# A change to a kernel

A Trainium2 kernel in raw Bass. Each change is traced through the code before it is run; then its result is given, and at the end why.

## The inputs

From the reference program:

~~~python
kernel_name = 'mk_prb_d2_jaxref_r8_09b2d6'
~~~

The reference program's inputs, by name, type and shape:

~~~text
L0_attn_x: float32 [8, 512, 128]
L0_attn_norm_w: float32 [128]
L0_attn_Wq: float32 [128, 128]
L0_attn_Wk: float32 [128, 128]
L0_attn_Wv: float32 [128, 128]
L0_attn_Wqf: float32 [8, 16]
L0_attn_Wkf: float32 [8, 16]
L0_attn_Wout: float32 [256, 128]
L0_ffn_w1_w: float32 [512, 128]
L0_ffn_w1_s: float32 [512]
L0_ffn_w2_w: float32 [512, 128]
L0_ffn_w2_s: float32 [512]
L0_ffn_h1_w: float32 [512, 512]
L0_ffn_h1_s: float32 [512]
L0_ffn_h2_w: float32 [512, 512]
L0_ffn_h2_s: float32 [512]
L0_ffn_w3_w: float32 [128, 512]
L0_ffn_w3_s: float32 [128]
L1_attn_Wq: float32 [128, 128]
L1_attn_bq: float32 [128]
L1_attn_Wk: float32 [128, 128]
L1_attn_bk: float32 [128]
L1_attn_Wv: float32 [128, 128]
L1_attn_bv: float32 [128]
L1_attn_Wo: float32 [128, 128]
L1_attn_bo: float32 [128]
L1_attn_ln_gamma: float32 [128]
L1_attn_ln_beta: float32 [128]
L1_ffn_Wg: float32 [8, 128]
L1_ffn_W1: float32 [8, 128, 512]
L1_ffn_b1: float32 [8, 512]
L1_ffn_W2: float32 [8, 512, 128]
L1_ffn_b2: float32 [8, 128]
~~~

## The kernel

This version passes the check below. Parts that the changes do not touch are left out, as marked.

~~~python
from contextlib import ExitStack
import math
import concourse.bass as bass
from concourse import mybir
F32 = mybir.dt.float32
F32R = mybir.dt.float32r
BF16 = mybir.dt.bfloat16
I32 = mybir.dt.int32
U32 = mybir.dt.uint32
ALU = mybir.AluOpType
ACT = mybir.ActivationFunctionType
AX_X = mybir.AxisListType.X
P = 128
NB, T = 8, 512
FIRST, LAST = 0, NB - 1
NT = T // P
H, D = 16, 8
G, HG = 4, 4
ROWS = 32
SG, SH = H // 2, 2
# ... lines 21 to 23 left out
SLOTS_Q, SLOTS_K = ((0, 3, 1), (3, 5, 1), (5, 6, 1)), ((1, 6, 2), (0, 5, 4), (2, 3, 1))
ONE_PAIR = 1.0 + 0x3F80 / 2 ** 23
FC = 4
E = 8
WIN = 64
WQ = P + WIN
LIN, CAUSAL, SLIDE = range(3)
# ... lines 31 to 40 left out
LOW = 2 * NT * WQ
SENT, FETCHED, PLACED = 3 * 16, SH * 16, 2 * SH * 16
# ... lines 43 to 52 left out
FULL = -(-((NB - 1) * T - E * (P - 1)) // P)
REST = TILES - FULL
# ... lines 55 to 83 stand in the diff
    units, a = [], 0
    def score(a):
        n = a % PAIRS
        if a < PAIRS:
            return [LIN_UNITS[n]] + ([f"rows{LIN}_{LIN_TURN[n]}"] if n in LIN_TURN else [])
        return ([CAUSAL_UNITS[n]] if before else []) + ([f"rows{LIN}_1"] if n == 15 else []) +\
            ([f"cols{LIN}"] if n == 21 else []) + ([f"rows{CAUSAL}_{CAUSAL_TURN[n]}"] if before and n in CAUSAL_TURN else []) +\
            (["slide_max"] if n == turned_at(before) else [])
    for d, (kind, n) in enumerate(maxima(before)):
# ... lines 93 to 96 left out
        units += [(SMAX_UNITS if kind == "smax" else CMAX_UNITS)[n]]
# ... lines 98 to 104 left out
def slide_order(before, this, after):
    units = []
    for n in range(len(SLIDE_UNITS)):
# ... lines 108 to 110 left out
        units += ["q1", "k1"] if n == 8 and after else []
        units += [f"rows{CAUSAL}_1"] if n == 10 and before else []
        units += ["qm1"] if n == 10 and after else []
        units += [f"cols{CAUSAL}"] if n == 13 and before else []
        units += [f"{which}{c}" for c in range(FC) for which in ("gate", "up")] if n == GATES_AT and after else []
# ... lines 116 to 134 stand in the diff
    return ROUTED + (AT_MAXIMA - ROUTED) * (n + 1) // PAIRS
LISTED, LISTED_REST = {3: 0, 7: 1, 10: 2}, {3: 0, 8: 1, 13: 2}
def tail_order():
    units = ["prefix"]
    def score(n):
        return [CAUSAL_UNITS[n]] + ([f"rows{CAUSAL}_{CAUSAL_TURN[n]}"] if n in CAUSAL_TURN else [])
    for n in range(PAIRS):
        units += [CMAX_UNITS[n]] + (["gatesT"] if n == 15 else []) + (["causal_max0"] if n == HALF else [])
    units += ["causal_max1"]
    for n in range(PAIRS):
        units += score(n)
    return units + [f"rows{CAUSAL}_1", f"cols{CAUSAL}", "mixed_causal"]
PARTS = {"opening": (False, False, True), "first": (False, True, True), "steady": (True, True, True), "last": (True, True, False),
         "tail": (True, False, False)}
TIMES = {"opening": 1, "first": 1, "steady": NB - 2, "last": 1, "tail": 1}
BANKS = 7
# ... lines 151 to 156 left out
def places_of(part, units):
    at, done, place, ring = 0, [0] * BANKS, {}, BANKS
    over = -len(units) % BANKS
    passed = {"hT1": over} if units[0] == "hT1" else dict.fromkeys(("h1_1", "h1_2", "h1_3", "h2_0", "h2_1", "h2_2")[:over], 1) if "h1_1" in units else {}
    for unit in units:
        if part == "tail" or (part, unit) == ("last", f"rows{SLIDE}_1"):
            ring = TAIL_BANKS
        at += passed.get(unit, 0)
        place[unit] = at % ring, done[at % ring]
        done[at % ring] += 1
        at += 1
    return place
PLACE = {part: places_of(part, units) for part, units in UNITS.items()}
def units_in(part, bank):
    return sum(at == bank for at, _ in PLACE[part].values())
def units_before(part, bank):
    done = 0
    for other in PARTS:
        if other == part:
            return done
        done += units_in(other, bank) * TIMES[other]
SHAPES = {
    "x": (NB, T, P), "wq": (P, P), "wqT": (P, P), "wk": (P, P), "wv": (P, P), "wqfT": (16, P), "wkfT": (16, P),
    "wout": (2, P, P), "norm_w": (P, 1),
    "w1T": (P, T), "w2T": (P, T), "h1T": (T, T), "h2T": (T, T), "w3T": (T, P),
    "s1": (P, FC), "s2": (P, FC), "sh1": (P, FC), "sh2": (P, FC), "s3": (P,),
# ... lines 183 to 188 left out
def build(nc, dram, out):
    with ExitStack() as ctx:
# ... lines 191 to 194 left out
        wq, wk, wv, wqm = (sb(n, [P, P]) for n in ("wq_s", "wk_s", "wv_s", "wqm_s"))
# ... lines 196 to 202 left out
        s1, s2, sh1, sh2 = (sb(n + "_s", [P, FC]) for n in ("s1", "s2", "sh1", "sh2"))
# ... lines 204 to 210 left out
        earlier = sb("earlier_s", [P, E * E])
# ... lines 212 to 249 left out
        hidden_c = [probs[:, 2 + c // 3, T * (c % 3):T * (c % 3 + 1)] for c in range(FC)]
        spare = sb("spare", [P, T // 2])
        masked = [x.bitcast(BF16)[:, T * n:T * (n + 1)]
# ... lines 253 to 261 left out
        wqT, blocks, bdm = (probs[:, 0, P * n:P * (n + 1)] for n in range(3))
        causal_f, slide_f = x1[:, 0, :], x1[:, 1:3, :].rearrange("p a n -> p (a n)")[:, 0:WQ]
        s3 = y[:, 0, :]
        wqfT, wkfT = (probs[0:16, 1, P * n:P * (n + 1)] for n in range(2))
        bank = [pb(f"bank{i}") for i in range(BANKS)]
# ... lines 267 to 295 left out
        S = {name: ctx.enter_context(nc.semaphore(name)) for name in counts}
        def due(name, sequence, count):
            (b, ahead), each = sequence, counts[name]
            return b * each + (ahead * each + count)
# ... lines 300 to 315 left out
        def bank_of(run, unit):
            return bank[PLACE[run[0]][unit][0]]
# ... lines 318 to 337 left out
        def slots_view(name, n):
            first, behind, step = (SLOTS_K if name in ("k1", "k2") else SLOTS_Q)[n]
            return by_slot(name)[:, first:behind:step, :]
        def slots_src(name, n):
            first, behind, step = (SLOTS_K if name in ("k1", "k2") else SLOTS_Q)[n]
            return parts_of[name][n].unsqueeze(1).to_broadcast([P, len(range(first, behind, step)), T])
        @block.sync
        def _(sp):
# ... lines 346 to 375 left out
            def send(sequence, name, n):
                sem = ("high", "mid", "low")[n]
                sp.wait_ge(S[f"{sem}_{name}"], due(f"{sem}_{name}", sequence, 1))
                sp.dma_start(slots_view(name, n), slots_src(name, n)).then_inc(S[f"sent_{name}"], 16)
# ... lines 380 to 389 left out
            def fetch_sent(sequence, name):
                sp.wait_ge(S[f"sent_{name}"], due(f"sent_{name}", sequence, SENT))
                fetch(name)
# ... lines 393 to 402 left out
            def store(run, result_of):
                sp.wait_ge(taken_sem(run, "mixed_causal"), taken_at(run, "mixed_causal"))
                sp.dma_start(out_v[result_of], y[:, :, :]).then_inc(S["stored"], 16)
# ... lines 406 to 410 left out
            def body(run, before, this, after):
# ... lines 412 to 416 left out
                if this:
                    place_max(run, "slide_max", mrow_s, Q1, "placed_s")
# ... lines 419 to 446 stand in the diff
                    if before:
                        sp.wait_ge(S["heads_out1"], due("heads_out1", (b, -1), G))
                    if after:
                        if part == "first":
                            sp.wait_ge(S["keys2_cleared"], 1)
                        sp.wait_ge(S["sent_k2"], due("sent_k2", (b, 0), SENT))
                        fetch("k2", LOWER)
                        fetch_sent((b, 0), "q2")
                        fetch("k2", UPPER, "upper")
                    else:
                        load_tiles(XB, XB + 2)
                        for name in ("k2", "q2"):
                            sp.wait_ge(S[f"sent_{name}"], due(f"sent_{name}", (b, 0), SENT))
                        for half, sem in ((LOWER, "slots"), (UPPER, "upper")):
                            fetch("k2", half, sem)
                            fetch("q2", half, sem)
# ... lines 463 to 488 left out
            def load_experts():
                done = ("steady", LAST - 1)
                sp.wait_ge(full_sem(done, "h1_3"), full_at(done, "h1_3"))
# ... lines 492 to 512 left out
        def _(pe):
# ... lines 514 to 538 left out
            def dense_low(run, unit, layer, c, terms=range(3 * FC)):
                w, w_low, x, x_low = layer
                to = bank_of(run, unit) if terms[0] else to_bank(run, unit)
# ... lines 542 to 546 left out
            def scores_into(run, unit, parts):
                to = to_bank(run, unit)
                for at, left, right in parts:
                    mm = pe.matmul(to[:, at:at + right.shape[1]], left, right, start=True, stop=True, skip_group_check=True)
                mm.then_inc(full_sem(run, unit), 1)
# ... lines 552 to 559 stand in the diff
            def causal_max(run, n):
                def part(h, j, at):
                    return at, q_part(Q2, h, P * j, P), K2b[:, h, 0:P * (j + 1)]
                p, u = n // 5, n % 5
                h = 2 * p + u // 2
                if u == 4:
                    parts = [part(2 * p, 1, 0), part(2 * p + 1, 1, 256)]
                else:
                    parts = [part(h, 2, 0), part(h, 0, 384)] if u % 2 else [part(h, 3, 0)]
                scores_into(run, CMAX_UNITS[n], parts)
            def tri_scores(run, units, keys, buf, n):
                def part(h, j, at):
                    return at, keys[:, h, P * j:P * (j + 1)], q_part(buf, h, P * j, TRI_N[j])
                p, u = n // 5, n % 5
                h = 2 * p + u // 2
                if u == 4:
                    parts = [part(2 * p, 2, 0), part(2 * p + 1, 2, 256)]
                else:
                    parts = [part(h, 1, 0), part(h, 3, 384)] if u % 2 else [part(h, 0, 0)]
                scores_into(run, units[n], parts)
            def slide_scores(run, n):
                h, parts = n // 2, []
# ... lines 582 to 584 left out
            def weigh(sequence, kind, g, other=None):
# ... lines 586 to 589 left out
                else:
                    pe.wait_ge(S[f"masked{kind}"], due(f"masked{kind}", sequence, 2 * g + 2))
                if g == 2:
                    pe.wait_ge(S[f"heads_copied{kind}"], due(f"heads_copied{kind}", sequence, 1))
                elif g == 0 and other:
                    pe.wait_ge(S[f"heads_copied{other[0]}"], due(f"heads_copied{other[0]}", other[1], G // 2))
# ... lines 596 to 615 left out
            def causal(run, sequence, n):
                if run[0] == "tail" and n == HALF:
                    pe.wait_ge(S["placed_last"], PLACED)
                elif n % HALF == 0:
                    pe.wait_ge(S["placed_c"], due("placed_c", sequence, PLACED * (n // HALF + 1)))
                tri_scores(run, CAUSAL_UNITS, K2b, Q2, n)
            def mix_causal(run):
                wait_taken(run, f"cols{CAUSAL}")
# ... lines 624 to 629 left out
            def mix_first(run):
                for kind in (LIN, SLIDE):
                    wait_taken(run, f"cols{kind}")
# ... lines 633 to 657 left out
            def pairs_stage(run, before):
# ... lines 659 to 666 left out
                def beside_causal(n):
# ... lines 668 to 679 left out
                    if n == turned_at(before):
                        turn_max(run, "slide_max", mx_s[:, :], SMAX_UNITS[-1])
                pe.wait_ge(S["slots_k1"], due("slots_k1", now, FETCHED))
                pe.wait_ge(S["upper_k1"], due("upper_k1", now, FETCHED))
                pe.wait_ge(S["slots_qm1"], due("slots_qm1", now, 16))
                a = 0
                for d, (kind, n) in enumerate(maxima(before)):
                    while a < scores_by(before, d):
                        linear(a) if a < PAIRS else beside_causal(a - PAIRS)
                        a += 1
                    if d == third_at(before):
# ... lines 691 to 698 stand in the diff
                    if (kind, n) == ("cmax", HALF):
                        pe.wait_ge(S["upper_k2"], due("upper_k2", previous, FETCHED))
                    slide_max(run, n) if kind == "smax" else causal_max(run, n)
# ... lines 702 to 707 left out
                while a < 2 * PAIRS:
                    beside_causal(a - PAIRS)
                    a += 1
            def slide_stage(run, before, this, after):
                _, b = run
                now, nxt, previous = (b, 0), (b, 1), (b, -1)
                if this:
                    pe.wait_ge(S["placed_s"], due("placed_s", now, PLACED))
                for n in range(len(SLIDE_UNITS)):
                    if this:
                        slide_scores(run, n)
                    if n == 4 and after:
                        pe.wait_ge(S["hrow1"], due("hrow1", nxt, 1))
                        turn(run, "hT1", lambda t: hrow[:, t, :])
                    if n == 7 and after:
                        pe.wait_ge(S["xn1"], due("xn1", nxt, 1))
# ... lines 724 to 732 left out
                    if n == 10 and after:
                        if not this:
                            pe.wait_ge(S["setup_done"], 1)
                        project(run, "qm1", wqm[:, :], hT[:, :])
                    if n in SLIDE_WEIGH and this:
                        weigh(now, SLIDE, SLIDE_WEIGH[n], (CAUSAL, previous) if before else (LIN, now))
# ... lines 739 to 746 left out
                            project(run, f"up{c}", w2T[:, c * P:(c + 1) * P], xnT[:, :])
                    if n == 18 and before:
# ... lines 749 to 754 stand in the diff
                    wait_taken(run, f"up{c}")
                whole = h1T_whole, h2T_whole
                dense(run, "h1_0", whole[0], hidden_a, 0)
                dense(run, "h1_1", whole[0], hidden_a, 1)
                project_rows(run, "v1", hT, wv[:, :])
                dense(run, "h1_2", whole[0], hidden_a, 2)
                dense(run, "h1_3", whole[0], hidden_a, 3)
                for c in range(FC):
                    wait_taken(run, f"h1_{c}")
# ... lines 764 to 769 stand in the diff
                layer1, layer2 = (h1T, low_h1, high_a, parts_a), (h2T, low_h2, high_b, parts_b)
                if after:
# ... lines 772 to 775 left out
                    project_rows(run, "v1", hT, wv[:, :])
                    pe.wait_ge(S["a_low"], due("a_low", now, FC))
                    dense_low(run, "h1_0", layer1, 0, range(2 * FC, 3 * FC))
# ... lines 779 to 801 stand in the diff
                    run_tiles(0, MIXED)
                pe.wait_ge(S["hrow2"], due("hrow2", now, 1))
# ... lines 804 to 809 stand in the diff
                if not after:
                    run_tiles(MIXED, QUERIED)
                pe.wait_ge(S["xn2"], due("xn2", now, 1))
                turn(run, "xnT2", lambda t: xn[:, t, :])
                project_rows(run, "v2", hT, wv1[:, :])
                if after:
                    dense_low(run, "h2_3", layer2, 3)
                wait_taken(run, "xnT2")
                project_rows(run, "logits", xnT, wgT[:, :], E)
                if not after:
                    run_tiles(QUERIED, ROUTED)
            def tail_stage(run):
# ... lines 822 to 824 left out
                for n in range(PAIRS):
                    if n == 0:
                        pe.wait_ge(S["slots_k2"], due("slots_k2", previous, FETCHED))
                        pe.wait_ge(S["slots_q2"], due("slots_q2", previous, 16))
                    if n == HALF:
                        pe.wait_ge(S["upper_k2"], due("upper_k2", previous, FETCHED))
# ... lines 831 to 875 left out
            def begin_tiles(run):
                for at in range(TAIL_BANKS, BANKS):
# ... lines 878 to 881 left out
            def run_tiles(first, behind):
                for i in range(first, behind):
                    if i + 2 < K2 * TILES:
                        tile_turn(i + 2)
                    if i + 1 < K2 * TILES:
                        tile_in(i + 1)
                    tile_back(i)
            pe.wait_ge(S["setup_weights"], 16 * SETUP_LOADS)
            pe.matmul(bank[BANKS - 2][:, 0:P], wqfT, wkfT, start=True, stop=True).then_inc(S["setup_pe"], 1)
            pe.wait_ge(S["setup_dve"], 1)
            pe.matmul(bank[BANKS - 2][:, P:2 * P], wqT, bdm, start=True, stop=True).then_inc(S["setup_pe"], 1)
            pe.wait_ge(S["first_weights"], 16 * FIRST_LOADS)
            slide_stage(("opening", -1), False, False, True)
            first_dense(("opening", -1))
            pairs_stage(("first", FIRST), False)
# ... lines 897 to 909 left out
        def _(act):
# ... lines 911 to 918 left out
            def probs_from(run, unit, to, func, scale, bias, n=512):
                act.wait_ge(full_sem(run, unit), full_at(run, unit))
                bank = bank_of(run, unit)[:, 0:n]
                if len(to.shape) == 3:
                    bank = bank.rearrange("p (a n) -> p a n", a=2)
                return act.activation(to, bank, func, scale=scale, bias=bias).then_inc(taken_sem(run, unit), 1)
# ... lines 925 to 930 left out
            def tri_unit(run, units, slot, n, func, scale, bias):
                half, u = n % 5 // 2, n % 5
# ... lines 933 to 937 left out
            def copy_heads(sequence, kind, pair):
                act.wait_ge(S[f"heads_out{kind}"], due(f"heads_out{kind}", sequence, 2 * pair + 2))
                act.activation(ot[:, :], heads[:, :], ACT.Identity).then_inc(S[f"heads_copied{kind}"], 1)
            def gelu(run, unit, to, scale):
                evacuate(run, unit, to, ACT.Gelu, scale=scale).then_inc(taken_sem(run, unit), 1)
# ... lines 943 to 972 left out
            def slide_stage(run, before, this, after):
                _, b = run
                now, nxt, previous = (b, 0), (b, 1), (b, -1)
# ... lines 976 to 1001 left out
            def dense_stage(run, this, after):
                part, b = run
                now = (b, 0)
                if after:
# ... lines 1006 to 1010 left out
                    for c in range(FC):
# ... lines 1012 to 1022 stand in the diff
                    evacuate(run, "hT2", hT[:, :], ACT.Identity, scale=gamma[:, 0:1], bias=beta[:, 0:1]).then_inc(taken_sem(run, "hT2"), 1)
# ... lines 1024 to 1029 stand in the diff
                    act.wait_ge(S["high_q2"], due("high_q2", now, 1))
                    act.dma_start(slots_view("q2", 0), slots_src("q2", 0)).then_inc(S["sent_q2"], 16)
# ... lines 1032 to 1039 stand in the diff
                        run_tiles(MIXED, ROUTED)
                if after:
                    if not this:
                        gelu(run, "h2_2", hidden_c[2], sh2[:, 2:3])
                    gelu(run, "h2_3", hidden_c[3], sh2[:, 3:4])
# ... lines 1045 to 1085 left out
        def _(pool):
            def mask_tri(run, sequence, kind, units, p):
# ... lines 1088 to 1095 left out
                pool.affine_select(out=last, in_=last, compare_op=ALU.is_ge, fill=0.0, base=0,
                                   pattern=[[0, 2], [1, P]], channel_multiplier=-1).then_inc(S[f"masked{kind}"], 1)
# ... lines 1098 to 1143 left out
            def split_rest(sequence, names):
                for name in names:
                    pool.wait_ge(S[f"rest_{name}"], due(f"rest_{name}", sequence, 1))
                    pool.tensor_copy(parts_of[name][1], rest_of[name]).then_inc(S[f"mid_{name}"], 1)
                for name in names:
                    pool.wait_ge(S[f"mid_{name}"], due(f"mid_{name}", sequence, 1))
                    pool.tensor_tensor(parts_of[name][2], rest_of[name], parts_of[name][1], ALU.subtract).then_inc(S[f"low_{name}"], 1)
            def wait_whole(last):
                opening = ("opening", -1)
                pool.wait_ge(full_sem(opening, last), full_at(opening, last))
# ... lines 1154 to 1182 left out
            def body(run, before, this, after):
                _, b = run
                now, nxt, previous = (b, 0), (b, 1), (b, -1)
                for p in range(H // 2):
                    mask_tri(run, now, LIN, LIN_UNITS, p)
                    if before and p >= 2:
                        send_row(previous, p - 2)
# ... lines 1190 to 1196 stand in the diff
                        if p < 2:
                            send_row(previous, H // 2 - 2 + p)
                for p in range(H // 2):
# ... lines 1200 to 1207 stand in the diff
                    pool.wait_ge(S["stored"], due("stored", now, 0))
                pool.tensor_tensor(y[:, :, :], x1[:, :, :], bo1[:, :].unsqueeze(1).to_broadcast([P, NT, P]), ALU.add)\
# ... lines 1210 to 1257 left out
            pool.tensor_tensor(w3T[:, :, :], w3T[:, :, :], s3.unsqueeze(1).to_broadcast([P, FC, P]), ALU.mult).then_inc(S["w3_scaled"], 1)
            send_after()
            wait_whole("h1_3")
# ... lines 1261 to 1278 left out
        def _(dve):
# ... lines 1280 to 1298 left out
            def first_stats(sequence):
                dve.wait_ge(S["x_loaded"], due("x_loaded", sequence, 16))
                stats(sequence, 1, x_in, EPS_RMS)
            def take(run, unit, to, view=lambda x: x[:, :]):
                dve.wait_ge(full_sem(run, unit), full_at(run, unit))
                dve.tensor_copy(to, view(bank_of(run, unit))).then_inc(taken_sem(run, unit), 1)
            def split_rest(run, sequence, name, bias=None):
                high, rest = parts_of[name][0], rest_of[name]
                dve.wait_ge(S[f"high_{name}"], due(f"high_{name}", sequence, 1))
                if bias is None:
                    ins = dve.tensor_tensor(rest, bank_of(run, name)[:, :], high, ALU.subtract)
                else:
                    ins = dve.scalar_tensor_tensor(out=rest, in0=bank_of(run, name)[:, :], scalar=bias, in1=high, op0=ALU.add, op1=ALU.subtract)
                ins.then_inc(taken_sem(run, name), 1)
                dve.wait_ge(taken_sem(run, name), taken_at(run, name))
                dve.sem_inc(S[f"rest_{name}"], 1)
# ... lines 1315 to 1317 left out
            def take_v1(run):
                dve.wait_ge(full_sem(run, "v1"), full_at(run, "v1"))
                to, heads_in = V1.rearrange("p t a i c -> p (t a) i c"), bank_of(run, "v1")[:, :].rearrange("p (n b i d) -> p n b i d", b=2, i=HG, d=D)
                for b in range(2):
                    first = (D + 1) * (b + 1)
                    last = dve.tensor_copy(to[:, :, :, first:first + D], heads_in[:, :, b])
                last.then_inc(taken_sem(run, "v1"), 1)
            def take_v2(run):
                dve.wait_ge(full_sem(run, "v2"), full_at(run, "v2"))
                heads_in = bank_of(run, "v2")[:, :].rearrange("p (t g i d) -> p t g i d", t=NT, g=G, d=D)
                bias = bv1[:, :].rearrange("p (g i d) -> p g i d", g=G, d=D)
                for g in range(G):
                    first = (D + 1) * (g % 2 + 1)
# ... lines 1331 to 1349 stand in the diff
                def to_of(h, j):
# ... lines 1351 to 1355 left out
                if u == 4:
                    parts = [part(2 * p, 1, 0), part(2 * p + 1, 1, 256)]
                else:
                    parts = [part(h, 2, 0), part(h, 0, 384)] if u % 2 else [part(h, 3, 0)]
                row_max(run, CMAX_UNITS[n], parts)
            def negate_max(run, unit, mrow, sem, sequence, nth):
                dve.wait_ge(full_sem(run, unit), full_at(run, unit))
                top = bank_of(run, unit)[0:mrow.shape[0], 0:P]
                dve.tensor_scalar(mrow[:, 0, :], top, -1.0, None, ALU.mult).then_inc(S[sem], 1)
# ... lines 1365 to 1367 left out
            def copy_heads(sequence, kind, pair):
                dve.wait_ge(S[f"heads_out{kind}"], due(f"heads_out{kind}", sequence, 2 * pair + 2))
                dve.tensor_copy(ot[:, :], heads[:, :]).then_inc(S[f"heads_copied{kind}"], 1)
# ... lines 1371 to 1393 left out
            def shift_logits(run, now):
                dve.wait_ge(taken_sem(run, "logits"), taken_at(run, "logits"))
# ... lines 1396 to 1420 left out
            def weigh_experts(now):
# ... lines 1422 to 1426 left out
                dve.tensor_tensor(gates[:, :, :], exs[:, :, :], rsum[:, :].unsqueeze(2).to_broadcast([P, NT, E]), ALU.mult).then_inc(S["gated"], 1)
# ... lines 1428 to 1522 left out
            def gate(run, c, to):
                dve.wait_ge(taken_sem(run, f"gate{c}"), taken_at(run, f"gate{c}"))
                dve.wait_ge(full_sem(run, f"up{c}"), full_at(run, f"up{c}"))
                dve.scalar_tensor_tensor(out=to, in0=bank_of(run, f"up{c}")[:, :], scalar=s2[:, c:c + 1],
                                         in1=hidden_a[c], op0=ALU.mult, op1=ALU.mult).then_inc(taken_sem(run, f"up{c}"), 1)
# ... lines 1528 to 1530 left out
            def low_hidden(run, now, c):
                dve.wait_ge(S["b_high"], due("b_high", now, c + 1))
                dve.wait_ge(taken_sem(run, f"h1_{c}"), taken_at(run, f"h1_{c}"))
                dve.tensor_tensor(parts_b[c], whole_b[:, c, :], high_b[c].bitcast(F32), ALU.subtract).then_inc(S["b_low"], 1)
            def take_gates(run):
                take(run, "gatesT", gatesT[0:E, :], lambda x: x[0:E, :])
            def pairs_stage(run, before, after):
                _, b = run
                now, previous = (b, 0), (b, -1)
                def beside_scores(a):
                    n = a % PAIRS
                    if a in LIN_TURN:
                        divide_rows(run, now, LIN, LIN_TURN[a])
                    if a == PAIRS + 15:
# ... lines 1545 to 1547 left out
                    if a == PAIRS + 21:
                        take(run, f"cols{LIN}", attnT[:, LIN, :])
                    if a >= PAIRS and n in CAUSAL_TURN and before:
# ... lines 1551 to 1558 stand in the diff
                        beside_scores(a)
                        a += 1
                    if d == third_at(before):
# ... lines 1562 to 1564 left out
                        dve.tensor_tensor(xs[:, :, :], bank_of(run, "third_layer")[:, :].rearrange("p (t n) -> p t n", n=P), xa[:, :, :], ALU.add)\
                            .then_inc(taken_sem(run, "third_layer"), 1)
                    slide_max(run, n) if kind == "smax" else causal_max(run, n)
# ... lines 1568 to 1578 left out
            def slide_stage(run, before, this, after):
                _, b = run
                now, nxt, previous = (b, 0), (b, 1), (b, -1)
                if before and after:
                    normalize(nxt, 1, x_in)
                for n in range(len(SLIDE_UNITS)):
# ... lines 1585 to 1607 left out
                    if n == 26 and this:
                        divide_rows(run, now, SLIDE, 0)
# ... lines 1610 to 1615 left out
                if this:
                    mask_middle(run, H // 2 - 1)
            def dense_stage(run, this, after):
# ... lines 1619 to 1645 stand in the diff
                        for i in range(2):
# ... lines 1647 to 1652 stand in the diff
                    split_rest(run, now, "q2", bq1[:, 0:1])
                    split_low(now, "k2")
                    split_low(now, "q2")
                    if not after:
                        run_tiles(MIXED, QUERIED)
                    take(run, "xnT2", xnT[:, :])
                    take_v2(run)
                    take(run, "logits", lg[:, :, :], lambda x: x[:, 0:NT * E].rearrange("p (t e) -> p t e", e=E))
# ... lines 1661 to 1664 left out
            def tail_stage(run):
# ... lines 1666 to 1692 left out
                take(run, f"cols{CAUSAL}", attnT[:, CAUSAL, :])
# ... lines 1694 to 1696 left out
            def run_tiles(first, behind):
                for i in range(first + 2, min(behind + 2, K2 * TILES)):
                    stage_tile(i)
                    take_xT(i)
            first_stats((0, 0))
            dve.memset(heads[:, :], 0.0)
            dve.memset(mx_c[:, :], 0.0)
            dve.memset(mx_s[:, :], 0.0)
            dve.wait_ge(S["setup_weights"], 16 * SETUP_LOADS)
            dve.wait_ge(S["setup_pe"], 1)
            dve.tensor_tensor(bdm, bank[BANKS - 2][:, 0:P], blocks, ALU.mult).then_inc(S["setup_dve"], 1)
            normalize((0, 0), 1, x_in)
            dve.wait_ge(S["setup_pe"], 2)
            dve.tensor_copy(wqm[:, :], bank[BANKS - 2][:, P:2 * P]).then_inc(S["setup_done"], 1)
            dve.memset(K1[:, 0:H // 2, :].bitcast(F32), 0.0).then_inc(S["keys1_cleared"], 1)
            slide_stage(("opening", -1), False, False, True)
            dense_stage(("opening", -1), False, True)
            dve.wait_ge(S["gate_weights"], 16 * GATE_LOADS)
            dve.wait_ge(S["cleared"], 1)
            dve.tensor_copy(causal_neg[:, T - P:T], causal_f)
# ... lines 1717 to 1722 stand in the diff
            dense_stage(("first", FIRST), True, True)
            for b in range(1, LAST):
# ... lines 1725 to 1731 left out
def lay_out(i):
# ... lines 1733 to 1742 left out
    return {
        "x": c(i["L0_attn_x"]), "wq": c(i["L0_attn_Wq"]), "wqT": c(np.transpose(i["L0_attn_Wq"])), "wk": c(i["L0_attn_Wk"]),
        "wv": c(i["L0_attn_Wv"]), "wqfT": c(np.tile(np.transpose(i["L0_attn_Wqf"]), (1, H))),
        "wkfT": c(np.tile(np.transpose(i["L0_attn_Wkf"]), (1, H))), "wout": c(np.reshape(i["L0_attn_Wout"], (2, P, P))),
# ... lines 1747 to 1770 left out
~~~

## The check

Each version is built for the chip and then run in the instruction-level simulator with its race detector on. The run must end, and the outputs must be finite and agree with the reference within bounds. A version can fail by a data race, a semaphore race, a deadlock, NaN or inf, wrong values, a read of memory that it has not written, or a refusal by the build. The simulator fills memory that was never written with NaN and refuses most reads of bytes that still belong to an earlier tile.

## Change 1, to the kernel above

~~~diff
--- before.py
+++ after.py
@@ -55,29 +55,35 @@
 READY = K2 * FULL
 def tri_units(tag):
     return [f"{tag}{u}" for p in range(H // 2) for u in (f"{2 * p}a", f"{2 * p}b", f"{2 * p + 1}a", f"{2 * p + 1}b", f"_{p}")]
+def slide_unit(n):
+    return "ab"[n % 2], n // 2
 def slide_units(tag):
-    return [f"{tag}{h}{u}" for h in range(H) for u in "ab"]
+    return [tag + "{}{}".format(*slide_unit(n)) for n in range(2 * H)]
 GROUP = 10
 PAIRS = G * GROUP
 LIN_UNITS, CMAX_UNITS, CAUSAL_UNITS = tri_units("lin"), tri_units("cmax"), tri_units("causal")
 SMAX_UNITS, SLIDE_UNITS = slide_units("smax"), slide_units("slide")
 HALF = PAIRS // 2
-AHEAD, LEAD = 12, 8
+EARLY, AHEAD, LEAD = 10, 8, 10
 def maxima(before):
-    sliding = [("smax", n) for n in range(len(SMAX_UNITS))]
+    sliding = [("smax", n) for n in range(EARLY, len(SMAX_UNITS))]
     return sliding[:AHEAD] + [("cmax", n) for n in range(PAIRS)] + sliding[AHEAD:] if before else sliding
+SCORED = AHEAD + PAIRS + 10
 def scores_by(before, d):
     if not before:
-        return 8 + (PAIRS - 8) * d // (len(SMAX_UNITS) - 1)
-    return LEAD * d // AHEAD if d < AHEAD else LEAD + 61 * (d + 1 - AHEAD) // 60
+        return 8 + (PAIRS - 8) * d // (len(SMAX_UNITS) - EARLY - 1)
+    if d < AHEAD:
+        return LEAD * d // AHEAD
+    return min(LEAD + (PAIRS + HALF - LEAD) * (d - AHEAD) // (SCORED - AHEAD), 2 * PAIRS)
 def third_at(before):
-    return 8 if before else 0
+    return 4 if before else 0
 def turned_by(d):
     return {AHEAD + HALF + 2: 0, AHEAD + PAIRS + 2: 1}.get(d)
 LIN_WEIGH, LIN_TURN = {16: 0, 26: 1, 36: 2}, {33: 0}
 CAUSAL_WEIGH, CAUSAL_TURN = {16: 0, 26: 1, 36: 2}, {33: 0}
 GATES_AT = len(SLIDE_UNITS) // 2 - 1
 SLIDE_WEIGH, SLIDE_TURN = {12: 0, 20: 1}, {25: 0}
+STATS_AT = 24
 def turned_at(before):
     return 31 if before else 0
 def pairs_order(before):
@@ -116,19 +122,28 @@
         units += ["mixed_causal"] if n == 18 and before else []
         units += [f"rows{SLIDE}_{SLIDE_TURN[n]}"] if n in SLIDE_TURN and this else []
     return units
+EARLY_AT = {"h1_1": (0, 0), "h1_2": (0, 2), "h1_3": (2, 4), "cols": (4, 6), "h2_0": (6, 8), "h2_1": (8, 10), "h2_2": (10, 10)}
 def dense_order(this, after):
+    def early(behind):
+        return [SMAX_UNITS[n] for n in range(*EARLY_AT[behind])] if after else []
     units = (["h1_0", "v1"] if this else ["h1_0"]) if after else []
-    units += (["h1_1", "h1_2"] if this else ["h1_1", "v1", "h1_2"]) if after else []
+    units += (["h1_1"] + early("h1_1") + ["h1_2"] + early("h1_2") if this else ["h1_1", "v1", "h1_2"]) if after else []
     units += [f"rows{SLIDE}_1"] if this else []
     units += ["h1_3"] if after else []
+    units += early("h1_3") if this else []
     units += [f"cols{SLIDE}"] if this else []
+    units += early("cols") if this else []
     units += ["h2_0"] if after else []
+    units += early("h2_0") if this else []
     units += ["mixed_first"] if this else []
     units += ["h2_1"] if after else []
+    units += early("h2_1") if this else []
     units += ["h2_2"] if after else []
-    units += ["hT2", "k2", "q2", "xnT2", "v2"] if this else []
+    units += ["hT2"] if this else []
+    units += early("h2_2") if this else []
+    units += ["k2", "q2", "xnT2", "v2"] if this else []
     units += ["h2_3"] if after else []
-    units += ["logits"] if this else []
+    units += ["logits"] if this else SMAX_UNITS[:EARLY] if after else []
     return units
 MIXED, QUERIED, ROUTED, AT_MAXIMA = 2, 3, 8, 37
 def tiles_by(n):
@@ -419,28 +434,27 @@
                 if after:
                     for name in ("q1", "k1", "qm1"):
                         send((b, 1), name, 0)
-                if before and this:
-                    store(run, b - 1)
                 if this and after:
                     load_x((b, 1), (b + 2) & (NB - 1))
                 if after:
-                    for n in (1, 2):
-                        for name in ("q1", "k1", "qm1"):
-                            send((b, 1), name, n)
+                    for name, n in (("q1", 1), ("k1", 1), ("q1", 2), ("k1", 2), ("qm1", 1), ("qm1", 2)):
+                        send((b, 1), name, n)
+                if before and this:
+                    store(run, b - 1)
                 if not after:
                     sp.wait_ge(S["lists_ready"], 1)
                     sp.wait_ge(S["rows_sent"], due("rows_sent", (b, 0), 0))
                     load_tiles(0, XB)
                 if after:
+                    sp.wait_ge(S["sent_k1"], due("sent_k1", (b, 1), SENT))
+                    fetch_sent((b, 1), "qm1")
                     if this:
                         sp.wait_ge(taken_sem(run, SLIDE_UNITS[-1]), taken_at(run, SLIDE_UNITS[-1]))
                     if part == "opening":
                         sp.wait_ge(S["keys1_cleared"], 2)
-                    sp.wait_ge(S["sent_k1"], due("sent_k1", (b, 1), SENT))
                     fetch("k1", LOWER)
-                    fetch_sent((b, 1), "qm1")
+                    fetch_sent((b, 1), "q1")
                     fetch("k1", UPPER, "upper")
-                    fetch_sent((b, 1), "q1")
                 if this:
                     for n in range(3):
                         send((b, 0), "k2", n)
@@ -552,8 +566,8 @@
             def q_part(buf, h, a, n):
                 return buf[:, h // SH, a:a + n]
             def slide_max(run, n):
-                h, parts = n // 2, []
-                for j in (2 * (n % 2), 2 * (n % 2) + 1):
+                (half, h), parts = slide_unit(n), []
+                for j in (0, 1) if half == "a" else (2, 3):
                     first = 0 if j == 0 else P * j - WIN
                     parts.append((WQ * (j % 2), q_part(Q1, h, P * j, P), K1[:, h, first:P * (j + 1)]))
                 scores_into(run, SMAX_UNITS[n], parts)
@@ -691,8 +705,6 @@
                         if not before:
                             pe.wait_ge(S["w3_scaled"], 1)
                         third_layer(run)
-                    if (kind, n) == ("smax", 0):
-                        pe.wait_ge(S["slots_q1"], due("slots_q1", now, 16))
                     if (kind, n) == ("cmax", 0):
                         pe.wait_ge(S["slots_k2"], due("slots_k2", previous, FETCHED))
                         pe.wait_ge(S["slots_q2"], due("slots_q2", previous, 16))
@@ -749,6 +761,9 @@
                         mix_causal(run)
                     if n in SLIDE_TURN and this:
                         turn_heads(run, now, SLIDE, SLIDE_TURN[n])
+            def wait_slide_slots(sequence):
+                pe.wait_ge(S["slots_k1"], due("slots_k1", sequence, FETCHED))
+                pe.wait_ge(S["slots_q1"], due("slots_q1", sequence, 16))
             def first_dense(run):
                 pe.wait_ge(S["h1_weights"], 16 * HIDDEN_LOADS)
                 for c in range(FC):
@@ -764,6 +779,14 @@
                 pe.wait_ge(S["h2_weights"], 16 * HIDDEN_LOADS)
                 for c in range(FC):
                     dense(run, f"h2_{c}", whole[1], hidden_b, c)
+                wait_slide_slots((run[1], 1))
+                for n in range(EARLY):
+                    slide_max(run, n)
+            def early(run, behind):
+                for n in range(*EARLY_AT[behind]):
+                    if n == 0:
+                        wait_slide_slots((run[1], 1))
+                    slide_max(run, n)
             def dense_stage(run, after):
                 part, b = run
                 now = (b, 0)
@@ -779,23 +802,29 @@
                 weigh(now, SLIDE, 2)
                 if after:
                     dense_low(run, "h1_1", layer1, 1)
+                    early(run, "h1_1")
                 weigh(now, SLIDE, 3)
                 if after:
                     dense_low(run, "h1_2", layer1, 2)
+                    early(run, "h1_2")
                 turn_heads(run, now, SLIDE, 1)
                 if after:
                     dense_low(run, "h1_3", layer1, 3)
+                    early(run, "h1_3")
                 turn_attn(run, SLIDE)
                 if after:
+                    early(run, "cols")
                     for c in range(FC):
                         pe.wait_ge(S["b_high"], due("b_high", now, c + 1))
                         dense_low(run, "h2_0", layer2, 0, range(c, c + 1))
                     dense_low(run, "h2_0", layer2, 0, range(FC, 2 * FC))
                     pe.wait_ge(S["b_low"], due("b_low", now, FC))
                     dense_low(run, "h2_0", layer2, 0, range(2 * FC, 3 * FC))
+                    early(run, "h2_0")
                 mix_first(run)
                 if after:
                     dense_low(run, "h2_1", layer2, 1)
+                    early(run, "h2_1")
                     dense_low(run, "h2_2", layer2, 2, range(9))
                 else:
                     begin_tiles(run)
@@ -804,6 +833,7 @@
                 turn(run, "hT2", lambda t: hrow[:, t, :])
                 if after:
                     dense_low(run, "h2_2", layer2, 2, range(9, 3 * FC))
+                    early(run, "h2_2")
                 wait_taken(run, "hT2")
                 project(run, "k2", wk1[:, :], hT[:, :])
                 project(run, "q2", wq1[:, :], hT[:, :])
@@ -1012,11 +1042,14 @@
                         if this:
                             evacuate(run, f"h1_{c}", high_b[c], ACT.Gelu, scale=sh1[:, c:c + 1]).then_inc(S["b_high"], 1)
                         gelu(run, f"h1_{c}", whole_b[:, c, :] if this else hidden_b[c], sh1[:, c:c + 1])
+                        if c == 1 and this:
+                            copy_heads(now, SLIDE, 1)
                     if this:
                         act.wait_ge(S["heads_out2"], due("heads_out2", now, G))
                     for c in range(2):
                         gelu(run, f"h2_{c}", hidden_c[c], sh2[:, c:c + 1])
                 if this and not after:
+                    copy_heads(now, SLIDE, 1)
                     tile_gelu(0)
                     run_tiles(0, MIXED)
                 if this:
@@ -1024,6 +1057,8 @@
                     if after:
                         act.wait_ge(S["sent_q1"], due("sent_q1", (b, 1), SENT))
                         act.wait_ge(S["sent_qm1"], due("sent_qm1", (b, 1), SENT))
+                    if after:
+                        gelu(run, "h2_2", hidden_c[2], sh2[:, 2:3])
                     split_high(run, now, "k2", bk1[:, 0:1])
                     split_high(run, now, "q2", bq1[:, 0:1])
                     split_mid(now, "k2")
@@ -1032,8 +1067,6 @@
                     split_mid(now, "q2")
                     act.wait_ge(S["mid_q2"], due("mid_q2", now, 1))
                     act.dma_start(slots_view("q2", 1), slots_src("q2", 1)).then_inc(S["sent_q2"], 16)
-                    if after:
-                        gelu(run, "h2_2", hidden_c[2], sh2[:, 2:3])
                     act.wait_ge(S["low_q2"], due("low_q2", now, 1))
                     act.dma_start(slots_view("q2", 2), slots_src("q2", 2)).then_inc(S["sent_q2"], 16)
                     if not after:
@@ -1190,7 +1223,7 @@
                     if not before:
                         beside_masks(p)
                 for p in range(H // 2):
-                    if p == 7 and after:
+                    if p == 6 and after:
                         power(nxt, 1)
                     if before:
                         mask_tri(run, previous, CAUSAL, CAUSAL_UNITS, p)
@@ -1200,8 +1233,10 @@
                     mask_slide(run, p)
                     if p == 1 and after:
                         add_input(nxt)
-                if after:
-                    split_rest(nxt, ("q1", "k1", "qm1"))
+                    if p == 3 and after:
+                        split_rest(nxt, ("q1", "k1"))
+                    if p == 4 and after:
+                        split_rest(nxt, ("qm1",))
                 power(now, 2)
                 pool.wait_ge(S["x1_ready"], due("x1_ready", now, 1))
                 if before:
@@ -1331,19 +1366,19 @@
                     last = dve.tensor_tensor(V2[:, :, g // 2, :, first:first + D], heads_in[:, :, g],
                                              bias[:, g].unsqueeze(1).to_broadcast([P, NT, HG, D]), ALU.add)
                 last.then_inc(taken_sem(run, "v2"), 1)
-            def row_max(run, unit, parts):
+            def row_max(run, unit, parts, in_place=False):
                 dve.wait_ge(full_sem(run, unit), full_at(run, unit))
-                beside = masked[PLACE[run[0]][unit][0]]
+                beside = bank_of(run, unit) if in_place else masked[PLACE[run[0]][unit][0]]
                 for to, at, mask in parts:
                     n = mask.shape[1]
                     last = dve.tensor_tensor_reduce(beside[:, at:at + n], bank_of(run, unit)[:, at:at + n], mask, 1.0, NEG, ALU.add, ALU.max, to)
                 last.then_inc(taken_sem(run, unit), 1)
             def slide_max(run, n):
-                h = n // 2
+                half, h = slide_unit(n)
                 def part(j, at):
                     to = (h % SH) * SG * NT + (h // SH) * NT + j
                     return mx_s[:, to:to + 1], at, slide_neg[:, WIN if j == 0 else 0:WQ]
-                row_max(run, SMAX_UNITS[n], [part(2, 0), part(3, WQ)] if n % 2 else [part(0, 0), part(1, WQ)])
+                row_max(run, SMAX_UNITS[n], [part(2, 0), part(3, WQ)] if half == "b" else [part(0, 0), part(1, WQ)], n < EARLY)
             def causal_max(run, n):
                 def part(h, j, at):
                     return to_of(h, j), at, causal_neg[:, T - P * (j + 1):T]
@@ -1551,8 +1586,8 @@
                         divide_rows(run, previous, CAUSAL, CAUSAL_TURN[n])
                     if a == PAIRS + turned_at(before):
                         negate_max(run, "slide_max", mrow_s, "negated_s", now, 1)
-                        if after:
-                            first_stats((b, 1))
+                    if a == PAIRS + STATS_AT and after:
+                        first_stats((b, 1))
                 a = 0
                 for d, (kind, n) in enumerate(maxima(before)):
                     while a < scores_by(before, d):
@@ -1619,27 +1654,36 @@
                 _, b = run
                 now, nxt = (b, 0), (b, 1)
                 low = this and after
+                def early(behind):
+                    for n in range(*EARLY_AT[behind]):
+                        slide_max(run, n)
+                if after and not this:
+                    take_v1(run)
                 if this:
                     if low:
                         low_hidden(run, now, 0)
-                    copy_heads(now, SLIDE, 1)
-                if after:
-                    take_v1(run)
-                if this:
-                    if low:
                         low_hidden(run, now, 1)
+                        early("h1_1")
+                        dve.wait_ge(S["heads_out2"], due("heads_out2", now, G))
+                        take_v1(run)
+                        low_hidden(run, now, 2)
+                        early("h1_2")
                     divide_rows(run, now, SLIDE, 1)
                     if low:
-                        low_hidden(run, now, 2)
+                        early("h1_3")
+                        low_hidden(run, now, 3)
                     take(run, f"cols{SLIDE}", attnT[:, SLIDE, :])
                     if low:
-                        low_hidden(run, now, 3)
+                        early("cols")
+                        early("h2_0")
                     dve.wait_ge(full_sem(run, "mixed_first"), full_at(run, "mixed_first"))
                     dve.tensor_tensor(x1[:, :, :], bank_of(run, "mixed_first")[:, :].rearrange("p (t n) -> p t n", n=P), xs[:, :, :], ALU.add)\
                         .then_inc(taken_sem(run, "mixed_first"), 1)
                     dve.wait_ge(taken_sem(run, "mixed_first"), taken_at(run, "mixed_first"))
                     dve.sem_inc(S["x1_ready"], 1)
                     stats(now, 2, x1, EPS_LN)
+                    if low:
+                        early("h2_1")
                     if not after:
                         for i in range(2):
                             stage_tile(i)
@@ -1647,6 +1691,8 @@
                             take_xT(i)
                         run_tiles(0, MIXED - 1)
                     normalize(now, 2, x1)
+                    if low:
+                        early("h2_2")
                     if not after:
                         run_tiles(MIXED - 1, MIXED)
                     split_rest(run, now, "k2", bk1[:, 0:1])
@@ -1717,6 +1763,8 @@
             dve.tensor_scalar(slide_top[:, :], slide_f[:, WIN:P], -1.0, HUGE, ALU.is_ge, ALU.mult)
             dve.tensor_copy(slide_neg[:, :], slide_f).then_inc(S["masks_ready"], 1)
             dve.wait_ge(S["masks_ready"], 1)
+            for n in range(EARLY):
+                slide_max(("opening", -1), n)
             dve.wait_ge(S["later_weights"], 16 * LATER_LOADS)
             pairs_stage(("first", FIRST), False, True)
             slide_stage(("first", FIRST), *PARTS["first"])
~~~

### Trace

1. Hunks in order.
- Constants: new `slide_unit`; names become `smaxa0`; `EARLY, AHEAD, LEAD = 10, 8, 10`; `maxima` drops smax 0..9; new `scores_by`; `third_at` 4; `STATS_AT = 24`.
- `dense_order`: smax 0..9 go into the dense stages by `EARLY_AT`, or to the end of the opening; bank places move.
- SP: sends reordered, `store` later; `fetch_sent(qm1)` moved above the wait on `SLIDE_UNITS[-1]`; q1 fetched before upper k1.
- PE `slide_max` uses `slide_unit`.
- PE `pairs_stage` loses the `slots_q1` wait.
- PE gains `wait_slide_slots` (`slots_k1`, `slots_q1`) and `early`, called in `first_dense` and `dense_stage`.
- ACT takes over `copy_heads(now, SLIDE, 1)` (`ot`, `heads`, `heads_copied2`); gelu `h2_2` moves before `split_high`.
- Pool: `power(nxt, 1)` at p 6; `split_rest` at p 3 and p 4.
- DVE: `row_max` in place in PSUM for n < 10; `first_stats` at `PAIRS + 24`; `dense_stage` reordered; ten `slide_max` in the opening (`mx_s`).

2. Unit mapping. `slide_unit(n)` gives half `"ab"[n % 2]` and head `n // 2`, as before. PE and DVE pick j in (0, 1) for "a" and (2, 3) for "b". The printed lookups go by index.

3. Does the PE order match the list? With `this and after` the list reads h1_0, v1, h1_1, h1_2, s0, s1, rows, h1_3, s2, s3, cols, s4, s5, h2_0, s6, s7, mixed_first, h2_1, s8, s9, h2_2, hT2, k2. PE issues the same; h2_2 opens with `range(9)` and its last terms use `bank_of`. In the opening, s0..s9 follow h2_3 in the list, on PE and on DVE. `passed` still pads to a multiple of 7.

4. `scores_by`. `SCORED` = 8 + 40 + 10 = 58, so the slope is 50/50. With `before` there are 22 + 40 = 62 entries: d = 7 gives 8, d = 8 gives 10, d = 38 gives 40, d = 61 gives 63. The closing `while` finishes to 80. Causal scores start at d = 39, after `turned_by` at d = 30. Index n = 20 needs scores_by ≥ 61, so d = 59, after the second turn at d = 50. The last smax, at d = 61, precedes `slide_max` at a = 71. Without `before`, d = 21 gives 8 + 32·21/21 = 40, so all linear scores come first.

5. `STATS_AT`. a = 64 is reached in the closing loop, once per stage, provided DVE's left-out loop also runs to 80. `first_stats` waits on `x_loaded`, whose load is issued earlier, in the steady parts in the previous body. Pool's earlier `power` depends only on that.

6. Which K1 heads do the early units read? n 0..9 gives h 0..4. `dve.memset(K1[:, 0:H // 2, :]...)` suggests LOWER is heads 0..7, covered by `slots_k1`. `Q1[:, h // SH]` is covered by `slots_q1`. Both waits use (b, 1), the value that the next stage used as (b + 1, 0). The removed `slots_q1` wait is therefore passed earlier on the same queue. `upper_k1` is still awaited before smax 16.

7. Deadlock through the fetches? s0 needs SP past `taken` of `SLIDE_UNITS[-1]`, `sent_k1`, `sent_qm1`, `sent_q1` and `store`. All of these come from slide-stage work of PE, ACT, DVE and Pool (splits at p 3 and 4). None needs a dense unit after h1_2. In the opening, the last of PE's s0..s9 wait on DVE, which first passes `gate_weights`, `cleared` and `masks_ready`; the printed lines tie none of them to later PE work.

8. Ring reuse in the dense stage: each unit waits for the one seven places back.
- h1_3 reuses h1_0's bank (ACT c = 0). s2 reuses v1's, s3 h1_1's, cols h1_2's.
- `take_v1` now waits `heads_out2` ≥ G, raised by `weigh(now, SLIDE, 3)`, which PE issues before h1_2. This keeps V1 from being overwritten under the weighing.
- s4 and s5 reuse s0 and s1; h2_0 reuses rows; s6 reuses h1_3; s7 and mixed_first reuse s2 and s3.
- hT2 reuses h2_0 (ACT). k2 reuses s6, q2 reuses s7, xnT2 reuses mixed_first, v2 reuses h2_1.
- h2_3 reuses s8 and logits reuses s9.
DVE takes in the order s0, s1, v1, rows, s2, s3, cols, s4..s7, mixed, s8, s9, and each take precedes the PE unit that needs the bank. No cycle.

9. ACT `copy_heads` after c = 1. It waits `heads_out2` ≥ 4, from `weigh` 3, which is issued after h1_1 and needs no later ACT work. PE's `turn_heads(SLIDE, 1)` comes after h1_2 and s0, s1. ACT copies before its c = 2 step, so nothing circles. The count of `heads_copied2` stays one per stage in both branches. Is `ot` free? Its earlier content was read by `turn_heads(SLIDE, 0)` in the slide stage. ACT has waited on `full` of h1_1, a later matmul. The Trainium skill (PSUM — Partial Sum Buffer) states that matmuls start and complete in program order. In the last part there is no h1 wait, but `heads_out2` ≥ 4 comes from matmuls that are later still.

10. Gelu `h2_2` moved. It waits `full` of h2_2, whose last terms follow `turn(hT2)` and precede `wait_taken(run, "hT2")`. ACT takes hT2, then h2_2, then k2: consistent. It still stands after the `sent_q1` and `sent_qm1` waits.

11. In-place `row_max`. Output and first input are the same fp32 PSUM range; the mask is in SBUF. The Trainium skill (PSUM — Partial Sum Buffer) allows VectorE 4-byte writes and one tensor input from PSUM, which this meets. The read follows `full_sem`, and the next PE write follows `taken_sem` on the last op. The two parts use columns 0..128 and 192..384 (or 0..192 and 192..384), which are disjoint. Later matmuls open with `start=True`.

12. `mx_s` written earlier. Columns for sequence b + 1 are written in dense stage b. The reader is PE's `turn_max` in pairs stage b. DVE's `negate_max` waited on that unit's `full`, before these writes. In the opening, the `dve.memset(mx_s...)` has the `masks_ready` wait on a later DVE op between it and the first write.

13. `fetch_sent(qm1)` ahead of the slide wait. Its target's readers include the linear scores of b, all in the pairs stage. `sent_qm1` descends from `project(run, "qm1")` at n = 10 of the slide stage, later on PE. The body of `fetch` is left out; Q1 and K1 fetches stay behind the `SLIDE_UNITS[-1]` wait.

14. Later `store`. Pool waits `stored` before it writes y, so the read of y stays guarded. Do the `low_*` splits on Pool at p 3 and 4 stall the masks? `rest_q1` and `rest_k1` come from units at n = 8, `rest_qm1` from n = 10, while mask p = 3 covers n 12..15. The DVE position of these splits is left out.

15. `first_stats((b, 1))` in the first part moves from a = 40 to a = 64, later. In steady parts it moves from 71 to 64, within the same stage, behind its own wait.

16. Weighing. No cycle, count mismatch or illegal operand follows from the printed lines. The remaining risks are a builder refusal of the in-place PSUM reduce and aliasing of buffers in left-out lines. The riskiest new access is `slide_max` reading K1 and Q1 in the dense stage, closed by `wait_slide_slots((run[1], 1))`, and on the write side by SP's wait on `SLIDE_UNITS[-1]`. The forecast is a pass.

Verdict before the run: it passes the check (chance of passing: 62 in 100).

### Result

The version failed with a data race.

~~~text
PsumBankConflict: PSUM bank conflict (core 0): PE WRITE(bank5) and the earlier DVE READ(bank5) both use PSUM bank 5, partitions 0-31, and nothing orders them: the earlier instruction is DVE instruction #23 and engine PE is only synchronized with DVE instructions through #22.
Prior Instruction I-16180 : DVE TensorCopy wait:S[setup_pe]>=2 out=[dt.float32@wqm_s_set:[[128, 128], [1, 128]]] in=[dt.float32@bank5_set+128:[[512, 128], [1, 128]]]  update:S[setup_done]++1
Current Instruction I-2020 :  PE Matmult wait:S[taken3]>=1 out=[dt.float32@bank5_set:[[512, 128], [1, 512]]] in=[dt.float32@hT_s_set:[[512, 128], [1, 512]], dt.float32@wq_s_set:[[128, 128], [1, 128]]] start_tensor_calc=True stop_tensor_calc=True tile_size=(128, 128) tile_position=(0, 0)  update:S[full5]++1
  Fil
~~~

## Trying a fix

PE's write to `bank5` carries `wq_s` and `full5`, so it is the opening's `q1`. DVE #23, the copy to `wqm_s`, reads `bank[BANKS - 2]`, also bank 5, and raises `setup_done`; PE is synchronized only through #22. The message is cut after `Fil`. Ending the opening with `SMAX_UNITS[:EARLY]` adds ten units, so `over` moves by -10 mod 7, that is +4, and every opening unit moves four banks on. `hT1` is now in bank 3, as `taken3` shows, and `q1` in bank 5; before, `q1` was in bank 1. PE waits for `setup_done` only at `n == 10`, before `qm1`, but `q1` comes at `n == 8`. The repair here orders DVE's read before `q1`. Taking the wait at `n == 7` does this for every placement from `q1` on; another fixed setup bank would again hang on the unit count. No other printed line reads that bank in setup.

~~~diff
--- before.py
+++ after.py
@@ -733,4 +733,6 @@
                         turn(run, "hT1", lambda t: hrow[:, t, :])
                     if n == 7 and after:
+                        if not this:
+                            pe.wait_ge(S["setup_done"], 1)
                         pe.wait_ge(S["xn1"], due("xn1", nxt, 1))
                         turn(run, "xnT1", lambda t: xn[:, t, :])
@@ -744,6 +746,4 @@
                         turn_heads(run, previous, CAUSAL, 1)
                     if n == 10 and after:
-                        if not this:
-                            pe.wait_ge(S["setup_done"], 1)
                         project(run, "qm1", wqm[:, :], hT[:, :])
                     if n in SLIDE_WEIGH and this:
~~~

The copy's own increment now precedes `q1` on PE's queue, and `qm1` is still behind the same wait. DVE raises `setup_done` before its opening `slide_stage` and needs only the setup matmuls, which PE has already issued, so no cycle is expected. No count changes. The main risk is a fault this early stop hid: the new bank places in the last part, the in-place reduce in PSUM, or a buffer shared in left-out lines. Chance of passing: 72 in 100.

The patched version deadlocked.

~~~text
DeadlockException: Deadlock detected!
simulate(): machine quiescent with 33 timeline(s) still parked — deadlock:
  core 0 I-11541: parked on SemWait { wait: SyncWait { sync_type: semaphore, id: 233, ant_name: Some("full2"), wait_mode: sem_ge_imm, wait_value: Some(15), wait_reg: None }, receive_overhead_ns: 8 }
  core 0 I-11543: parked on DeviceAcquire { device: Engine { engine: Activation, component: WAIT_STAGE }, role: OTHER, parts: DeviceParts { mask: 65535, mode: 0 } }
  core 0 I-11545: parked on DeviceAcquire { device: Engine { engine: Activation, component: WAIT_STAGE }, role: OTHER, parts: DeviceParts { mask: 65535, mode: 0 } }
  core 0 I-11547: parked on DeviceAcquire { device: Engine { engine: Activation, component: WAIT_STAGE }, role: OTHER, parts: DeviceParts { mask: 65535, mode: 0 } }
[cut]
~~~

### A second try, on top of the first

The bank conflict is gone; a deadlock that it hid now shows. `full2` is awaited at 15, with other entries parked on Activation; the list is cut. The opening puts four units in bank 2, so this is the eleventh of the first part, index 72. Its pairs stage counts 67 units (40 `lin`, 22 `smax`, `slide_max`, two `rows`, `cols`, `third_layer`); five slide units follow, and `hT1` is likely next. PE issues it after `hrow1` of block 1, likely raised by `normalize`, which follows `first_stats` and Pool's `power`. The first part took those statistics at `a == 40`; `PAIRS + STATS_AT` makes it 64. The head of `slide_stage` normalizes only with `before`, so the first part likely does it earlier, in left-out lines before 64, or its loop ends before. The repair must restore 40 there and keep 64 elsewhere.

~~~diff
--- before.py
+++ after.py
@@ -1587,5 +1587,5 @@
                     if a == PAIRS + turned_at(before):
                         negate_max(run, "slide_max", mrow_s, "negated_s", now, 1)
-                    if a == PAIRS + STATS_AT and after:
+                    if a == PAIRS + (STATS_AT if before else turned_at(before)) and after:
                         first_stats((b, 1))
                 a = 0
~~~

In the first part `first_stats` again follows `negate_max` at `a == 40`, as in the passing version, so Pool's `power` and DVE's normalization have their input whichever left-out line needs it. Steady parts keep 64, which their loop passes on its way to `CAUSAL_TURN` at 73, and they normalize `x_in` only in `slide_stage`. No count changes. The dense stages with early maxima, the steady parts and the last part's shifted bank places have not been shown to run, so another hidden fault is possible. Chance of passing: 66 in 100.

The patched version passed the check.

The runs confirm the repaired orders together, not on a chip. Each patch cures its fault; `xnT1` now follows `setup_done`, and the first part loses its later `first_stats`. The second cause guessed at left-out lines; the runs do not separate its alternatives. "No other printed line reads that bank": `bdm` does. "needs only the setup matmuls": DVE also needs `setup_weights`, `x_loaded` through `first_stats`, and whatever `normalize((0, 0), 1, x_in)` waits on. "must restore 40": other early points are untested. `hT1` would remain unguarded if moved to bank 5, because the wait comes after it.

## Why change 1 failed

Bank conflict. The setup matmuls use `bank[BANKS - 2]` outside the ring's semaphores, so the ring's waits say nothing about its readers. The Trainium skill (PSUM — Partial Sum Buffer) gives the rule: two engines on one bank and quadrant need a semaphore between them. Before the change, bank 5's first opening unit was `up0`, behind the `setup_done` wait. A chip is exposed too (not run): overlap raises a collision, and a late copy would read `q1` into `wqm`.

Deadlock. A producer may be moved later only while it stays ahead of whatever its own consumer chain holds up. Before the change, `turned_at(before)` is 0 in the first part, which put `first_stats` at `a == 40`, ahead of all that `beside_scores` does at later values of `a`. One offset for all parts removed that. Restoring the early point let the run end; whether a left-out `normalize` or a shorter loop stood in the way is not shown.

The trace in hindsight. Step 3 closed with "`passed` still pads to a multiple of 7". It took the padding as harmless, although the pad is added at `"hT1"` and moves every opening unit. No step visited the setup lines with their fixed bank, though step 1 noted "bank places move".

Step 5 rested on a left-out loop and did not ask where the first part consumes the statistics. Step 15 saw the move from 40 to 64 there and stopped at "later". The head of DVE's `slide_stage` normalizes only with `before`, which was the cue to treat the first part apart and lower the chance.

Step 8 is also wrong. "Each unit waits for the one seven places back" ignores the places that `passed` skips. Even without skips, its last two bullets are off: h2_2 reuses h2_0, hT2 s6, k2 s7, q2 mixed_first, xnT2 h2_1, v2 s8, h2_3 s9, logits h2_2. Its DVE order is wrong too: `early("h1_1")` is the empty range (0, 0), so the order begins v1, s0, s1, rows. The numbers of step 4 recount correctly.

To carry over. When a change adds or removes units in a list from which PSUM banks are computed, recompute the offsets. Then, for every bank named by a fixed index outside the ring, check that its new first user comes after the wait that frees it. When a change moves a producer, follow its consumers in each part separately.
